# A change to a kernel

A Trainium2 kernel in raw Bass. Each change is traced through the code before it is run; then its result is given, and at the end why.

## The inputs

From the reference program:

~~~python
kernel_name = 'mk_sandwich_d1_jaxref_r4_6f48b5'
~~~

The reference program's inputs, by name, type and shape:

~~~text
L0_attn_x: float32 [4, 1024, 256]
L0_attn_w1: float32 [256, 256]
L0_attn_w2: float32 [256, 256]
L0_attn_w3: float32 [256, 256]
L0_attn_conv_w: float32 [256, 1, 3]
L0_attn_conv_b: float32 [256]
L0_attn_A_w: float32 [512, 256]
L0_attn_A_b: float32 [512]
L0_attn_B_w: float32 [512, 256]
L0_attn_B_b: float32 [512]
L0_attn_C_w: float32 [256, 512]
L0_attn_C_b: float32 [256]
L0_attn_D_w: float32 [256, 256]
L0_attn_D_b: float32 [256]
L0_attn_dl_w: float32 [512, 256]
L0_attn_dl_b: float32 [512]
L0_ffn_ln_gamma: float32 [256]
L0_ffn_ln_beta: float32 [256]
L0_ffn_router_w: float32 [256, 8]
L0_ffn_gate_up_w: float32 [8, 256, 2048]
L0_ffn_down_w: float32 [8, 1024, 256]
L0_ffn_shared_gate_up_w: float32 [256, 512]
L0_ffn_shared_down_w: float32 [256, 256]
~~~

## The kernel

This version passes the check below. Parts that the changes do not touch are left out, as marked.

~~~python
import concourse.bass as bass
from concourse import mybir
from contextlib import ExitStack
F32 = mybir.dt.float32
F32R = mybir.dt.float32r
I32 = mybir.dt.int32
ALU = mybir.AluOpType
ACT = mybir.ActivationFunctionType
AX = mybir.AxisListType
P = 128
B, L, D, H = 4, 1024, 256, 512
E, F, FS, K = 8, 1024, 256, 2
T = B * L
DC, HC, FC, SC = D // P, H // P, F // P, FS // P
HALF = 512
HT = HALF // P
LT = L // P
TT = T // P
EPS = 1e-5
CLIP = 10.0
LINEAR = 16.0
DL_AT, A_AT, B_AT = 0, DC * H, DC * 2 * H
C_AT = DC * 3 * H
DD_AT = C_AT + HC * D
W_COLS = DD_AT + DC * D
W1_AT, W2_AT, W3_AT = 0, DC * D, 2 * DC * D
RT_AT = 3 * DC * D
F_COLS = RT_AT + DC * E
SGU_AT, SDN_AT = 0, DC * 2 * FS
S_COLS = SDN_AT + SC * D
V_CW, V_CB = 0, 3 * DC
V_AB = V_CB + DC
V_BB, V_DLB = V_AB + HC, V_AB + 2 * HC
V_CDB = V_DLB + HC
V_G, V_BE = V_CDB + 2 * DC, V_CDB + 3 * DC
V_COLS = V_BE + DC
G = 256
GT = G // P
NG = (T * K + E * (G - 1)) // G
CW = 4 * P + D
MAXG = T // G + 1
CAP = T + G
ROW = D + 4
ID, CODE, SECOND, MORE = D, D + 1, D + 2, D + 3
SPARE = E * CAP
WB = E * FC // B
WS = 3
X_AT, H_AT, D_AT, R_AT = 16, 0, 16, 16
GUW = 2 * 4 * P
XS = 5
def mixer(nc, x, w_e, w_s, weights, full, consts, shared, xs_dram, x1_dram, acc_dram, fill, vec, ident,
          tok_id, pad, zeros, neg_half, tables, group_expert, group_change, group_row, group_code, out):
    with ExitStack() as ctx:
        def sb(name, shape, dt=F32):
            return ctx.enter_context(nc.sbuf_tensor(name, shape, dt))
        def sem(name):
            return ctx.enter_context(nc.semaphore(name))
        w_both = sb("w_both", [P, 2 * W_COLS + HALF // 8], F32R)
        xs_hi = sb("xs_hi", [P, DC, L], F32R)
        xs_lo = sb("xs_lo", [P, DC, L], F32R)
        h_hi = [sb(f"h_hi{i}", [P, HC, HALF], F32R) for i in range(2)]
        h_lo = [sb(f"h_lo{i}", [P, HC, HALF], F32R) for i in range(2)]
        x_in = sb("x_in", [P, LT, D])
        u = sb("u", [P, DC, L + 2])
# ... lines 65 to 102 left out
        both_flat = sb("both", [P, E * LT])
# ... lines 104 to 106 left out
        before = sb("before", [P, P])
# ... lines 108 to 112 left out
        ones = sb("ones", [P, HALF])
        w_hi, w_lo = w_both[:, 0:W_COLS], w_both[:, W_COLS:2 * W_COLS]
        start_row, limits, group_no, number = tables
        star = sb("star", [P, 3], I32)
# ... lines 117 to 125 left out
        banks = [ctx.enter_context(nc.psum_tensor(f"bank{i}", [P, HALF], F32)) for i in range(8)]
# ... lines 127 to 154 left out
        carried_a, carried_h = sem("carried_a"), sem("carried_h")
        h_hi_ready, h_lo_ready = sem("h_hi_ready"), sem("h_lo_ready")
        s_done, s_ready = sem("s_done"), sem("s_ready")
        g_done, g_ready, z_ready = sem("g_done"), sem("g_ready"), sem("z_ready")
# ... lines 159 to 169 left out
        def free(engine, what):
            if what == "x_ps":
                engine.wait_ge(yn_ready, 2 * B + 1)
            elif what == "gu_ps":
                engine.wait_ge(s_hid, 4 * B)
            elif what == "down_ps":
                engine.wait_ge(s_out, 4 * B)
                engine.wait_ge(slots_ready, B + 2)
            elif what == "xg":
                engine.wait_ge(s_done, 4 * B + 2)
                engine.wait_ge(cv_ready, 4 * B + 2)
            elif what == "gate":
                engine.wait_ge(xs_lo_ready, 4 * B)
                engine.wait_ge(plan_ready, 1)
            elif what == "x1":
                engine.wait_ge(x1_stored, 16 + 32 * B)
            elif what == "acc":
                engine.wait_ge(ends_cleared, 16 * (E + 2))
                for i in range(2):
                    for f in range(2):
                        engine.wait_ge(s_stored[i][f], 16 * sum(buf_of(k) == i for k in range(2 * B)))
        flat = lambda v: v.rearrange("p a b -> p (a b)")
        quad = lambda v: v.rearrange("p (a b c) -> p a b c", a=2, b=2)
        xs_flat = [flat(v[:, :, :]) for v in (xs_hi, xs_lo)]
        d_base = (FC - 2) * GUW + D_AT
        gu_ring = [w_both[:, f * GUW:(f + 1) * GUW] for f in range(FC - 2)] + [v[:, 0:GUW] for v in xs_flat]
        d_ring = [w_both[:, d_base + f * 2 * D:d_base + (f + 1) * 2 * D] for f in range(FC - 2)]
        d_ring += [v[:, GUW + D_AT:GUW + D_AT + 2 * D] for v in xs_flat]
        u_flat, cv_flat, x_flat = flat(u[:, :, :]), flat(cv[:, :, :]), flat(x_in[:, :, :])
        x_home = [flat(v[:, :, :])[:, X_AT:X_AT + 2 * DC * G] for v in h_hi]
        h_home = [flat(v[:, :, :])[:, H_AT:H_AT + 4 * G] for v in h_lo]
        by_tile = lambda v: v.rearrange("p (t d) -> p t d", d=D)
        acc = [by_tile(flat(xnt[:, k, :, :])) for k in range(XS)] + [by_tile(x_flat[:, k * TC * D:(k + 1) * TC * D]) for k in range(2)]
        acc += [by_tile(flat(s[:, :, :]))]
        x1 = [by_tile(flat(v[:, :, :])[:, k * TC * D:(k + 1) * TC * D]) for v in (e_raw, e_high) for k in range(2)]
        homes = (gu_ring, d_ring, quad(u_flat[:, R_AT:R_AT + 2 * GT * ROW]), quad(x_home[0]), quad(x_home[1]),
                 u_flat[:, R_AT + 2 * GT * ROW:R_AT + 2 * GT * ROW + DC * G].rearrange("p (c g) -> p c g", g=G),
                 cv_flat[:, 0:4 * G].rearrange("p (i g) -> p i g", g=G),
                 h_home[0].rearrange("p (i g) -> p i g", g=G), h_home[1].rearrange("p (i g) -> p i g", g=G),
                 quad(cv_flat[:, 4 * G:4 * G + 2 * GT * D]), acc, x1, flat(xr[:, :, :]))
        e_sync, e_gpsimd, e_tensor, e_scalar, e_vector = experts(
            nc, ctx, w_s, xs_dram, acc_dram, x1_dram, out, group_expert, group_change, group_row, group_code, vec, ident, neg_half,
            homes, banks, star, free)
        block = ctx.enter_context(nc.Block())
        raw_w = xnt[:, :, :, :].rearrange("p s c l -> p (s c l)")
        y_n = g[:, :, :].rearrange("p c l -> p (c l)").rearrange("p (t d) -> p t d", d=D)
        LINKS = 17 + 2 * K
        UNITS = [(half, j) for half in range(2) for j in range(HC)]
        NU = len(UNITS)
        xt = cv
        counts = banks[5][:, LT * E:(LT + 2) * E]
        hid = [t[:, :, :] for t in (h, delta)]
        sh = [[a_cum[:, :].rearrange("p (t d) -> p t d", d=D), bx[:, :].rearrange("p (t d) -> p t d", d=D)],
              [x_in[:, 0:2, :], x_in[:, 2:4, :]]]
        def round_of(b, half):
            return (b, 0, LT) if b < B - 1 else (b + half, half * HT, HT)
        def hid_of(k):
            return hid[0 if k < B - 1 else k % 2]
        def buf_of(k):
            return 0 if k < B - 1 else k % 2
        def sh_of(k):
            return sh[buf_of(k)]
        def used(k):
            return 16 * sum(buf_of(i) == buf_of(k) for i in range(k))
        ORDER = {
            "sync":
# ... lines 236 to 239 left out
                "n10/3 xr1/3 n11/3 rw/3 st1/3 n12/3 sh/3 n13/3 n14/3 n15/3 sh/4 sh/5 ww/3 sh/6",
            "tensor":
                "t0/0 t1/0 t2/0 t3/0 u0/0 u1/0 u2/0 u3/0 dl0/0 dl1/0 A0/0 A1/0 dl2/0 dl3/0 b0/0 A2/0 b1/0 A3/0 A4/0 dl4/0 dl5/0 "
                "b2/0 A5/0 dl6/0 b3/0 A6/0 dl7/0 b4/0 d0.0/0 d0.1/0 b5/0 A7/0 d0.2/0 d0.3/0 b6/0 b7/0 d0.4/0 d0.5/0 t0/1 t1/1 "
# ... lines 244 to 307 left out
        def run(name, stages):
            for word in ORDER[name].split():
                stage, b = word.split("/")
                kind = stage.rstrip("0123456789.")
                stages[kind](int(b), *(int(i) for i in stage[len(kind):].split(".") if i))
        def W(hi_lo, at, c, width, lo=0, n=P):
            return hi_lo[:, at + c * width + lo:at + c * width + lo + n]
        @block.sync
        def _(sp):
            rows_of_star, weights_of_star, other_groups = e_sync(sp)
            def load_x(b, half):
                sp.dma_start(x_in[:, half * HT:(half + 1) * HT, :], x[b, rows_of(half), :].rearrange("(t p) d -> p t d", p=P)
                             ).then_inc(x_loaded[half], 16)
            def passed(semaphore, value):
                sp.wait_ge(semaphore, value)
                sp.sem_inc(sp_seen, 1)
            def rows_of(half):
                return slice(half * HALF, (half + 1) * HALF)
            def load_xr(b, half):
                k = b * 2 + half
                passed(x1_stored, k * 16 + 16)
                passed(n2_ready, k + 1)
                sp.dma_start(xr[:, :, :], x[b, rows_of(half), :].rearrange("(t p) d -> p t d", p=P)).then_inc(xr_loaded, 16)
            def store_x1(b, half):
                passed(x1_ready, b * 2 + half + 1)
                sp.dma_start(x1_dram[b, rows_of(half), :].rearrange("(t p) d -> p t d", p=P), xr[:, :, :]).then_inc(x1_stored, 16)
            def store_shared(k):
                for f in range(2):
                    rows = slice(k * HALF + f * 2 * P, k * HALF + (f + 1) * 2 * P)
                    sp.wait_ge(s_out, 2 * k + f + 1)
                    sp.dma_start(acc_dram[rows, :].rearrange("(t p) d -> p t d", p=P), sh_of(k)[f]).then_inc(s_stored[buf_of(k)][f], 16)
            def load_raw(c):
                sp.dma_start(e_raw[:, c % WS, :], w_e[c // FC, c % FC, :, :]).then_inc(e_raw_loaded[c % WS], 16)
            def next_chunk(b, n):
                c = b * WB + n
                slot = c % WS
                ahead = c + WS - 1
                if ahead < B * WB:
                    if c > 0:
                        sp.wait_ge(e_stored[ahead % WS], ahead // WS * 32)
                    load_raw(ahead)
                sp.wait_ge(e_lo_made, b * WB + n + 1)
                to = w_s[b * 2 + n // FC, n % FC, :, :]
                sp.dma_start(to[:, 0:CW], e_high[:, slot, :]).then_inc(e_stored[slot], 16)
                sp.dma_start(to[:, CW:2 * CW], e_raw[:, slot, :]).then_inc(e_stored[slot], 16)
            def load_weights(to, at, src, chunks, loaded):
                sp.dma_start(to[:, at:at + chunks * src.shape[1]].rearrange("p (c n) -> p c n", c=chunks),
                             src.rearrange("(c p) n -> p c n", p=P)).then_inc(loaded, 16)
# ... lines 356 to 371 left out
            def spare_rows(b):
                sp.wait_ge(consts_made, 2)
                sp.dma_start(xs_dram[SPARE:SPARE + G, :].rearrange("(p m) d -> p (m d)", p=P), spare).then_inc(ends_cleared, 16)
                sp.wait_ge(start_made, 1)
                sp.dma_start(acc_dram[T:T + G, :].rearrange("(p m) d -> p (m d)", p=P), zeros[:, 0:GT * D]).then_inc(ends_cleared, 16)
            def next_x(b, half):
                passed(t1_done, (b - 1) * 4 + 2 * half + 2)
                load_x(b, half)
            def first_rows(b):
                sp.wait_ge(star_ready, 1)
                sp.wait_ge(cv_ready, 4 * B + 2)
                for half in range(2):
                    sp.wait_ge(scattered[half], (B - 1) * 16 * HT * K)
                rows_of_star(b)
                rows_of_star(b, 1)
            def first_weights(b):
                sp.wait_ge(s_done, 4 * B + 2)
                for i in range(WS):
                    sp.wait_ge(e_stored[i], 32 * ((B * WB - 1 - i) // WS + 1))
                weights_of_star()
# ... lines 392 to 404 left out
        def _(pe):
            first_turn, all_groups = e_tensor(pe)
            def product(out, hi, lo, x_hi, x_lo, first, last):
                nc.tensor.matmul(out, hi, x_hi, start=first, stop=False)
                nc.tensor.matmul(out, hi, x_lo, start=False, stop=False)
                return nc.tensor.matmul(out, lo, x_hi, start=False, stop=last)
            def full(out, w, x, first, last):
                return nc.tensor.matmul(out, w, x, start=first, stop=last)
# ... lines 413 to 424 left out
            def u_product(b, n):
                half, o = n // 2, n % 2
                cols = slice(half * HALF, (half + 1) * HALF)
                if b == 0 and n == 0:
                    pe.wait_ge(w_full_loaded[0], 16)
                pe.wait_ge(xt_ready, b * 4 + 2 * half + 2)
                for c in range(DC):
                    i = full(banks[n][:, :], W(w_full, W1_AT, c, D, o * P), xt[:, c, cols], c == 0, c == DC - 1)
                i.then_inc(u_done, 1)
            def unit_product(b, n, at, bank, done):
                half, j = UNITS[n]
                cols = slice(half * HALF, (half + 1) * HALF)
                if b == 0 and n == 0:
                    pe.wait_ge(w_lo_ready, at // (DC * H) + 1)
                for c in range(DC):
                    if n in (0, HC):
                        pe.wait_ge(xs_lo_ready, b * 4 + 2 * half + c + 1)
                    i = product(banks[bank][:, :], W(w_hi, at, c, H, j * P), W(w_lo, at, c, H, j * P),
                                xs_hi[:, c, cols], xs_lo[:, c, cols], c == 0, c == DC - 1)
                i.then_inc(done, 1)
            def dl_unit(b, n):
                if n == 0:
                    pe.wait_ge(u_copied, b * 4 + 4)
                if b > 0 and n < 2:
                    pe.wait_ge((s_clipped, s_hid)[n], 2 * b)
                pe.wait_ge(delta_ready, b * NU + n + 1)
                unit_product(b, n, DL_AT, n % 2, dl_done)
            def a_unit(b, n):
                if n == 0:
                    pe.wait_ge(u_copied, b * 4 + 4)
                if b > 0 and n < 2:
                    pe.wait_ge((s_clipped, s_hid)[n], 2 * b)
                pe.wait_ge(da_ready, b * NU + n + 1)
                unit_product(b, n, A_AT, 2 + n % 2, a_done)
            def b_unit(b, n):
                pe.wait_ge(bx_ready, b * NU + n + 2)
                if n == 0 and b > 0:
                    pe.wait_ge(s_out, 2 * b)
                unit_product(b, n, B_AT, 4, b_done)
            def d_stage(b, half, d):
# ... lines 465 to 508 left out
                if d in (7, 8):
                    c = d - 7
                    if c == 0:
                        pe.wait_ge(n2_ready, k + 2)
                        pe.wait_ge(slots_ready, b + 1 if b < B - 1 else b + half + 1)
                        if half == 1:
                            pe.wait_ge(xnt_ready, 2 * k)
# ... lines 516 to 532 left out
                if d == 11:
# ... lines 534 to 537 left out
                    nc.tensor.matmul(counts[:, 0:E], before[:, :], count[:, :], start=True, stop=True)
                    nc.tensor.matmul(counts[:, E:2 * E], ones[:, 0:P], count[:, :], start=True, stop=True).then_inc(counts_done, 1)
            def sh_gate(k, f):
                if f == 0:
# ... lines 542 to 552 left out
            def sh_down(k, f):
                pe.wait_ge(s_hid, 2 * k + 2)
                if k or f:
                    pe.wait_ge(s_out, 2 * k + f)
                for t in range(2):
                    toks = slice((2 * f + t) * P, (2 * f + t + 1) * P)
                    for c in range(SC):
                        i = full(banks[4][:, t * D:(t + 1) * D], hid_of(k)[:, c, toks], W(w_sh, SDN_AT, c, D, 0, D),
                                 c == 0, c == SC - 1)
                i.then_inc(sd_done, 1)
# ... lines 563 to 566 left out
        def _(act):
# ... lines 568 to 570 left out
            def take_table(wanted):
                if wanted == "exp_ln" and table[0] != wanted:
                    act.preload_act_table_set("natural_log_exp_and_others")
                table[0] = wanted
            def split_high(b, n):
                at, src, chunks = weights[n]
                cols = slice(at, at + chunks * src.shape[1])
                act.wait_ge(w_raw_loaded[n], 16)
                nc.scalar.activation(w_hi[:, cols], raw_w[:, cols], ACT.Copy).then_inc(w_hi_ready, 1)
            def normalise_x(b, half):
                act.wait_ge(rs_ready, 2 * b + half + 1)
                for t in range(half * HT, (half + 1) * HT):
                    i = nc.scalar.activation(x_in[:, t, :], x_in[:, t, :], ACT.Identity, bias=nm[:, t:t + 1],
                                             scale=rs[:, t:t + 1])
                i.then_inc(xn_ready, 1)
            def copy_xt(b, n):
                half, c = n // 2, n % 2
                if n == 0 and b > 0:
                    act.wait_ge(xs_lo_ready, b * 4)
                act.wait_ge(t1_done, b * 4 + n + 1)
                nc.scalar.activation(xt[:, c, half * HALF:(half + 1) * HALF], banks[n][:, :], ACT.Copy).then_inc(xt_ready, 1)
            def copy_u(b, n):
                half, o = n // 2, n % 2
                if n == 0:
                    act.wait_ge(cv_ready, b * 4 + 2)
                act.wait_ge(u_done, b * 4 + n + 1)
                nc.scalar.activation(u[:, o, 1 + half * HALF:1 + (half + 1) * HALF], banks[n][:, :], ACT.Copy).then_inc(u_copied, 1)
            def conv_middle(b, n):
                half, o = n // 2, n % 2
                if b == 0:
                    act.wait_ge(vec_loaded, 16)
                act.wait_ge(u_copied, b * 4 + 3 + o)
                nc.scalar.activation(cv[:, o, half * HALF:(half + 1) * HALF], u[:, o, 1 + half * HALF:1 + (half + 1) * HALF], ACT.Identity,
                                     bias=vec[:, V_CB + o:V_CB + o + 1],
                                     scale=vec[:, V_CW + 3 * o + 1:V_CW + 3 * o + 2]).then_inc(cv0_ready, 1)
            def silu_cv(b, n):
                cols = (slice(None), n % 2, slice(n // 2 * HALF, (n // 2 + 1) * HALF))
                take_table("silu")
                act.wait_ge(cv_ready, b * 4 + n + 3)
                nc.scalar.activation(cv[cols], cv[cols], ACT.Silu).then_inc(silu_ready, 1)
            def round_xs(b, n):
                cols = (slice(None), n % 2, slice(n // 2 * HALF, (n // 2 + 1) * HALF))
                act.wait_ge(silu_ready, b * 4 + n + 1)
                if b > 0:
                    act.wait_ge(s_done, 4 * b + 2)
                nc.scalar.activation(xs_hi[cols], cv[cols], ACT.Copy).then_inc(xs_hi_ready, 1)
            def below_unit(b, n):
                half, j = UNITS[n]
                if b == 0 and n == 0:
                    act.wait_ge(cdb_made, 1)
                act.wait_ge(dl_done, b * NU + n + 1)
                act.wait_ge(da_ready, b * NU + n + 1)
                nc.scalar.activation(delta[:, n % 2, :], banks[n % 2][:, :], ACT.Relu, bias=knee[:, j:j + 1],
                                     scale=-1.0).then_inc(below_ready, 1)
            def exp_unit(b, n):
                take_table("exp_ln")
                act.wait_ge(below_ready, b * NU + n + 1)
                nc.scalar.activation(delta[:, n % 2, :], delta[:, n % 2, :], ACT.Exp, bias=linear[:, 0:1],
                                     scale=-1.0).then_inc(exp_ready, 1)
            def ln_unit(b, n):
                take_table("exp_ln")
                act.wait_ge(exp_ready, b * NU + n + 1)
                nc.scalar.activation(delta[:, n % 2, :], delta[:, n % 2, :], ACT.Ln, bias=1.0).then_inc(ln_ready, 1)
            def decay_unit(b, n):
                take_table("exp_ln")
                act.wait_ge(da_ready, b * NU + n + 3)
                nc.scalar.activation(decay[:, n % 2, :], decay[:, n % 2, :], ACT.Exp, scale=-1.0).then_inc(abar_ready, 1)
            def round_h(b, n):
                half, j = UNITS[n]
                act.wait_ge(h_ready, b * NU + n + 1)
                nc.scalar.activation(h_hi[half][:, j, :], h[:, n % 2, :], ACT.Copy).then_inc(h_hi_ready, 1)
            def d_stage(b, half, d):
                k = b * 2 + half
                if d in (0, 1):
# ... lines 645 to 649 left out
                    act.wait_ge(s_done, 2 * k + o + 3)
                    nc.scalar.activation(s[:, o, :], banks[6 + o][:, :], ACT.Identity, bias=cdb[:, o:o + 1]).then_inc(s_ready, 1)
                if d in (2, 3):
                    o = d - 2
# ... lines 654 to 685 left out
            def w_stage(b, n):
                c = b * WB + n
                act.wait_ge(e_raw_loaded[c % WS], c // WS * 16 + 16)
                if c >= WS:
                    act.wait_ge(e_stored[c % WS], c // WS * 32)
                nc.scalar.activation(e_high[:, (b * WB + n) % WS, :].bitcast(F32R), e_raw[:, (b * WB + n) % WS, :], ACT.Copy).then_inc(e_hi_made, 1)
            def sh_silu(k, f):
                take_table("silu")
                act.wait_ge(s_clipped, 2 * k + f + 1)
                nc.scalar.activation(hid_of(k)[:, f, :], hid_of(k)[:, f, :], ACT.Silu).then_inc(s_silu, 1)
            def sh_copy(k, f):
                act.wait_ge(sd_done, 2 * k + f + 1)
                if used(k):
                    act.wait_ge(s_stored[buf_of(k)][f], used(k))
                nc.scalar.activation(sh_of(k)[f], banks[4][:, :].rearrange("p (t d) -> p t d", d=D), ACT.Copy).then_inc(s_out, 1)
            run("scalar", {"p": split_high, "N": normalise_x, "t": copy_xt, "u": copy_u, "c": conv_middle, "S": silu_cv, "r": round_xs,
                           "be": below_unit, "exp": exp_unit, "ln": ln_unit, "abar": decay_unit, "hi": round_h, "d": d_stage, "w": w_stage,
# ... lines 703 to 705 left out
        def _(dve):
# ... lines 707 to 719 left out
            def split_low(b, n):
                at, src, chunks = weights[n]
                cols = slice(at, at + chunks * src.shape[1])
                dve.wait_ge(w_hi_ready, n + 1)
                nc.vector.tensor_tensor(w_lo[:, cols], raw_w[:, cols], w_hi[:, cols], ALU.subtract).then_inc(w_lo_ready, 1)
            def bias_sum(b):
                dve.wait_ge(vec_loaded, 16)
                nc.vector.memset(linear[:, :], LINEAR)
                nc.vector.tensor_scalar(knee[:, :], vec[:, V_DLB:V_DLB + HC], -1.0, LINEAR, ALU.mult, ALU.add)
                nc.vector.tensor_tensor(cdb[:, :], vec[:, V_CDB:V_CDB + DC], vec[:, V_CDB + DC:V_CDB + 2 * DC],
                                        ALU.add).then_inc(cdb_made, 1)
            def x_moments(b, half):
                tiles = slice(half * HT, (half + 1) * HT)
                dve.wait_ge(x_loaded[half], b * 16 + 16)
                moments(lambda t: x_in[:, half * HT + t, :], st[:, tiles, :], mv[:, tiles, :], HT, x_order, b * 2 + half + 1,
                        a_aggr, b * 2 + half + 1, ve[:, tiles], 1.0, EPS, mv_ready)
# ... lines 736 to 747 left out
            def xs_remainder(b, n):
                cols = (slice(None), n % 2, slice(n // 2 * HALF, (n // 2 + 1) * HALF))
                dve.wait_ge(xs_hi_ready, b * 4 + n + 1)
                nc.vector.tensor_tensor(xs_lo[cols], cv[cols], xs_hi[cols], ALU.subtract).then_inc(xs_lo_ready, 1)
            def delta_unit(b, n):
                half, j = UNITS[n]
                dve.wait_ge(ln_ready, b * NU + n + 1)
                nc.vector.scalar_tensor_tensor(out=delta[:, n % 2, :], in0=banks[n % 2][:, :],
                                               scalar=vec[:, V_DLB + j:V_DLB + j + 1], in1=delta[:, n % 2, :],
                                               op0=ALU.add, op1=ALU.max).then_inc(delta_ready, 1)
            def da_unit(b, n):
                half, j = UNITS[n]
                dve.wait_ge(delta_ready, b * NU + n + 3)
                dve.wait_ge(a_done, b * NU + n + 1)
                if b * NU + n >= 2:
                    dve.wait_ge(acum_ready, b * NU + n - 1)
                nc.vector.scalar_tensor_tensor(out=decay[:, n % 2, :], in0=banks[2 + n % 2][:, :],
                                               scalar=vec[:, V_AB + j:V_AB + j + 1], in1=delta[:, n % 2, :],
                                               op0=ALU.add, op1=ALU.mult).then_inc(da_ready, 1)
            def acum_unit(b, n):
# ... lines 768 to 775 left out
                nc.vector.tensor_tensor_scan(a_cum[:, :], decay[:, n % 2, :], zeros[:, 0:HALF],
                                             1.0 if first else carry_a[:, j:j + 1], ALU.mult, ALU.add).then_inc(acum_ready, 1)
                if first:
                    dve.wait_ge(acum_ready, b * NU + n + 1)
                    nc.vector.tensor_copy(carry_a[:, j:j + 1], a_cum[:, HALF - 1:HALF]).then_inc(carried_a, 1)
            def bx_unit(b, n):
                half, j = UNITS[n]
                dve.wait_ge(acum_ready, b * NU + n + 1)
                dve.wait_ge(b_done, b * NU + n + 1)
                if b > 0 or n > 0:
                    dve.wait_ge(h_ready, b * NU + n)
                if n == 0 and b > 0:
                    dve.wait_ge(s_stored[0][1], 16 * b)
                nc.vector.scalar_tensor_tensor(out=bx[:, :], in0=banks[4][:, :],
                                               scalar=vec[:, V_BB + j:V_BB + j + 1], in1=a_cum[:, :],
                                               op0=ALU.add, op1=ALU.mult).then_inc(bx_ready, 1)
            def h_unit(b, n):
# ... lines 793 to 800 left out
                nc.vector.tensor_tensor_scan(h[:, n % 2, :], ones[:, 0:HALF], bx[:, :],
                                             0.0 if first else carry_h[:, j:j + 1], ALU.mult, ALU.add).then_inc(h_ready, 1)
                if first:
                    dve.wait_ge(h_ready, b * NU + n + 1)
# ... lines 805 to 828 left out
                def link(i, step):
                    i.then_inc(route_steps, 1)
                    dve.wait_ge(route_steps, r * LINKS + step + 2)
                def wide(v):
                    return v.unsqueeze(2).to_broadcast([P, n, E])
# ... lines 834 to 857 left out
                    def share(i, step):
                        i.then_inc(meta_done, 1)
                        dve.wait_ge(meta_done, r * 3 + step)
# ... lines 861 to 902 left out
            def w_stage(b, n):
                dve.wait_ge(e_hi_made, b * WB + n + 1)
                nc.vector.tensor_tensor(e_raw[:, (b * WB + n) % WS, :], e_raw[:, (b * WB + n) % WS, :], e_high[:, (b * WB + n) % WS, :],
                                        ALU.subtract).then_inc(e_lo_made, 1)
            def sh_clip(k, f):
                dve.wait_ge(sg_done, 2 * k + f + 1)
                if buf_of(k) == 0:
                    dve.wait_ge(h_lo_ready, min(k + 1, B) * NU + 2)
                else:
                    dve.wait_ge(da_ready, B * NU + 2)
                if k >= 1:
                    dve.wait_ge(sd_done, 2 * k if k < B else 2 * k - 2)
                nc.vector.tensor_scalar(hid_of(k)[:, f, :], banks[2 * f][:, :], CLIP, -CLIP,
                                        ALU.min, ALU.max).then_inc(s_clipped, 1)
            def sh_times(k, f):
                dve.wait_ge(s_silu, 2 * k + f + 1)
                dve.wait_ge(su_done, 2 * k + f + 1)
                nc.vector.tensor_tensor(hid_of(k)[:, f, :], banks[2 * f + 1][:, :], hid_of(k)[:, f, :],
                                        ALU.mult).then_inc(s_hid, 1)
            def fullest(b):
                def chosen(i, step):
                    i.then_inc(star_steps, 1)
                    dve.wait_ge(star_steps, step)
# ... lines 926 to 941 left out
            def planned(i):
                n[0] += 1
                i.then_inc(steps, 1)
                dve.wait_ge(steps, n[0])
# ... lines 946 to 981 left out
        def _(pool):
            all_groups = e_gpsimd(pool)
            def root(rs, var, nm, minus_mean, order, count, ready):
                nc.gpsimd.tensor_tensor(rs, var, neg_half[:, 0:rs.shape[1]], ALU.pow).then_inc(order, 1)
                pool.wait_ge(order, count)
                nc.gpsimd.tensor_tensor(nm, minus_mean, rs, ALU.mult).then_inc(ready, 1)
# ... lines 988 to 999 left out
            def x_root(b, half):
                tiles = slice(half * HT, (half + 1) * HT)
                pool.wait_ge(mv_ready, 2 * b + half + 1)
                root(rs[:, tiles], ve[:, tiles], nm[:, tiles], mv[:, tiles, 0], root_a, 2 * b + half + 1, rs_ready)
            def h_remainder(b, n):
                half, j = UNITS[n]
                pool.wait_ge(h_hi_ready, b * NU + n + 1)
                nc.gpsimd.tensor_tensor(h_lo[half][:, j, :], h[:, n % 2, :], h_hi[half][:, j, :],
                                        ALU.subtract).then_inc(h_lo_ready, 1)
            def d_stage(b, half, d):
# ... lines 1010 to 1016 left out
                if d >= 12:
# ... lines 1018 to 1021 left out
                    for m in range(K):
                        nc.gpsimd.indirect_dma_start(
                            out=xs_dram, out_offset=bass.IndirectOffsetOnAxis(ap=slot_now[:, half, t, m:m + 1], axis=0),
                            in_=n2[:, half, t, :], in_offset=None).then_inc(scattered[half], 16)
            nc.gpsimd.memset(ident[:, :], 0.0)
            nc.gpsimd.memset(before[:, :], 1.0).then_inc(before_set, 1)
            pool.wait_ge(before_set, 1)
            nc.gpsimd.affine_select(out=ident[:, :], in_=ident[:, :], compare_op=ALU.not_equal, fill=1.0,
                                    base=0, pattern=[[-1, P]], channel_multiplier=1).then_inc(consts_made, 1)
            nc.gpsimd.affine_select(out=before[:, :], in_=before[:, :], compare_op=ALU.is_gt, fill=0.0,
# ... lines 1032 to 1039 left out
TC = 4
NC = TT // TC
def token_rows(dram):
    return dram.rearrange("b l d -> (b l) d").rearrange("(c t p) d -> c p t d", t=TC, p=P)
def experts(nc, ctx, w_s, xs_dram, acc_dram, x1_dram, out, group_expert, group_change, group_row, group_code, vec, ident, neg_half,
            homes, banks, star, free):
    def sb(name, shape, dt=F32):
        return ctx.enter_context(nc.sbuf_tensor(name, shape, dt))
    def sem(name):
        return ctx.enter_context(nc.semaphore(name))
    LAG = 3
    w_gu, w_d, rows, xg_hi, xg_lo, xg_f, gate, hg_hi, hg_lo, y, acc, x1, small = homes
    gu_hi, gu_lo = [part[:, 0:4 * P] for part in w_gu], [part[:, 4 * P:8 * P] for part in w_gu]
    d_hi, d_lo = [part[:, 0:D] for part in w_d], [part[:, D:2 * D] for part in w_d]
    ids = sb("ids", [P, 2, GT], I32)
    part = sb("part", [P, GT])
    share = sb("share", [P, 2, GT])
    meta_steps, meta_ready, seen = sem("meta_steps"), sem("meta_ready"), sem("waits_seen")
    cells = NC * TC
    st = small[:, 0:6 * cells].rearrange("p (c t k) -> p c t k", c=NC, k=6)
    mv = small[:, 6 * cells:8 * cells].rearrange("p (c t k) -> p c t k", c=NC, k=2)
    ve, rs, nm = [small[:, (8 + i) * cells:(9 + i) * cells].rearrange("p (c t) -> p c t", c=NC) for i in range(3)]
    acc_loaded = [sem(f"f_loaded{c}") for c in range(NC)]
    order, aggregated, moments = sem("f_order"), sem("f_aggregated"), sem("f_moments")
    rooted, rs_ready, normed = sem("f_rooted"), sem("f_rs_ready"), sem("f_normed")
    x1_moved, out_added = sem("x1_moved"), sem("out_added")
    sum_ready, sum_stored = sem("sum_ready"), sem("sum_stored")
    gu_ps, down_ps, x_ps = banks[0:2], [banks[2:4], banks[4:6]], banks[6]
    loaded = [sem(f"chunk_loaded{f}") for f in range(FC)]
    rows_loaded = [sem(f"x_rows_loaded{i}") for i in range(2)]
    x_turned, x_hi_ready, x_f_ready, x_lo_ready = sem("x_turned"), sem("x_hi_ready"), sem("x_f_ready"), sem("x_lo_ready")
    gu_done, down_done = sem("e_gu_done"), sem("e_down_done")
    clipped, silu_ready, h_ready = sem("e_clipped"), sem("e_silu"), sem("e_h_ready")
    h_hi_ready, h_lo_ready, y_ready = sem("e_h_hi"), sem("e_h_lo"), sem("e_y_ready")
    y_added = [sem(f"y_added{i}") for i in range(2)]
    def groups(eng, turn):
        turn(0, 0)
        with eng.Fori(0, (NG - 1) // 2) as i:
            for k in range(2):
                turn(i * 2 + 1 + k, 1 - k)
    assert NG % 2 == 1
    def sync(sp):
        def load_rows(g, par):
            row = sp.value_load(group_row[0:1, bass.ds(g, 1)], min_val=0, max_val=SPARE)
            sp.dma_start(rows[:, par, :, :], xs_dram[bass.ds(row, G), :].rearrange("(t p) d -> p t d", p=P)
                         ).then_inc(rows_loaded[par], 16)
        halves = lambda v: v.bitcast(F32).rearrange("p (h c) -> p h c", h=2)
        def chunk_parts(e, f):
            split = w_s[e, f, :, :].rearrange("p (h c) -> p h c", h=2)
            return split[:, :, 0:4 * P], split[:, :, 4 * P:CW]
        def load_chunk(g, f, e, new):
            sp.wait_ge(down_done, g * FC + f + 1)
            gu, d = chunk_parts(e, f)
            sp.dma_start(halves(w_gu[f]), gu, cond=new).then_inc(loaded[f], 16)
            sp.dma_start(halves(w_d[f]), d, cond=new).then_inc(loaded[f], 16)
        def turn(g, par):
            e = sp.value_load(group_expert[0:1, bass.ds(g, 1)], min_val=0, max_val=E - 1)
            new = sp.value_load(group_change[0:1, bass.ds(g, 1)], min_val=0, max_val=1)
            for f in range(FC):
                load_chunk(g, f, e, new)
                if f == 1:
                    if not (isinstance(g, int) and g == 0):
                        sp.wait_ge(x_turned, g * DC + DC)
                        sp.wait_ge(meta_ready, g)
                    load_rows(g + 1, 1 - par)
        def first_rows(b, par=0):
            row = sp.value_load(star[0:1, 1 + par:2 + par], min_val=0, max_val=SPARE)
            sp.dma_start(rows[:, par, :, :], xs_dram[bass.ds(row, G), :].rearrange("(t p) d -> p t d", p=P)
                         ).then_inc(rows_loaded[par], 16)
        def first_weights():
            e = sp.value_load(star[0:1, 0:1], min_val=0, max_val=E - 1)
            for f in range(FC):
                gu, d = chunk_parts(e, f)
                sp.dma_start(halves(w_gu[f]), gu).then_inc(loaded[f], 16)
                sp.dma_start(halves(w_d[f]), d).then_inc(loaded[f], 16)
        def others():
            def move_x1(c):
                if c % 2 == 0:
                    sp.dma_start(token_rows(out)[c, :, :, :], token_rows(x1_dram)[c, :, :, :]).then_inc(x1_moved, 16)
                else:
                    sp.dma_start(x1[c // 2], token_rows(x1_dram)[c, :, :, :]).then_inc(x1_moved, 16)
            sp.wait_ge(x_turned, 2 * DC)
            sp.wait_ge(meta_ready, 1)
            load_rows(2, 0)
# ... lines 1124 to 1144 left out
    def gpsimd(pool):
        def add_y(g, par):
            pool.wait_ge(y_ready, g + 3)
            if not (isinstance(g, int) and g == 0):
                pool.wait_ge(y_added[1 - par], (g_half(g, par) + par) * 16 * GT)
            pool.sem_inc(seen, 1)
            for t in range(GT):
                nc.gpsimd.indirect_dma_start(
                    out=acc_dram, out_offset=bass.IndirectOffsetOnAxis(ap=ids[:, par, t:t + 1], axis=0),
                    in_=y[:, par, t, :], in_offset=None, compute_op=ALU.add).then_inc(y_added[par], 16)
        def rest():
            free(pool, "acc")
            groups(pool, add_y)
            def root(c):
                pool.wait_ge(moments, c + 1)
                nc.gpsimd.tensor_tensor(rs[:, c, :], ve[:, c, :], neg_half[:, 0:TC], ALU.pow).then_inc(rooted, 1)
                pool.wait_ge(rooted, c + 1)
                nc.gpsimd.tensor_tensor(nm[:, c, :], mv[:, c, :, 0], rs[:, c, :], ALU.mult).then_inc(rs_ready, 1)
            def add_out(c):
                if c == 0:
                    pool.wait_ge(x1_moved, 16 * NC)
                pool.wait_ge(normed, c + 1)
                nc.gpsimd.dma_start(token_rows(out)[c, :, :, :], acc[c], accum_op=ALU.add).then_inc(out_added, 16)
            root(0)
            root(1)
            for c in range(2, NC):
                root(c)
                if c % 2 == 0:
                    add_out(c - 2)
            add_out(NC - 2)
        return rest
    def tensor(pe):
        def turn_rows(g, par, c):
            if c == 0:
                pe.wait_ge(rows_loaded[par], (g_half(g, par)) * 16 + 16)
                if isinstance(g, int) and g == 0:
                    free(pe, "x_ps")
            pe.wait_ge(x_f_ready, g * DC + c + 1)
            for t in range(GT):
                i = nc.tensor.transpose(x_ps[:, t * P:(t + 1) * P], rows[:, par, t, c * P:(c + 1) * P], ident[:, :])
            i.then_inc(x_turned, 1)
        def gate_up(g, par, f):
            pe.wait_ge(loaded[f], 32 if isinstance(g, int) and g == 0 else g * 32)
            if f == 0:
                pe.wait_ge(x_lo_ready, g * DC + DC)
            pe.wait_ge(h_ready, g * FC + f + 1)
            for m, at in enumerate((0, 2 * P)):
                out = gu_ps[f % 2][:, m * G:(m + 1) * G]
                for c in range(DC):
                    cols = slice(at + c * P, at + (c + 1) * P)
                    nc.tensor.matmul(out, gu_hi[f][:, cols], xg_hi[:, par, c, :], start=c == 0, stop=False)
                    nc.tensor.matmul(out, gu_hi[f][:, cols], xg_lo[:, par, c, :], start=False, stop=False)
                    i = nc.tensor.matmul(out, gu_lo[f][:, cols], xg_hi[:, par, c, :], start=False, stop=c == DC - 1)
            i.then_inc(gu_done, 1)
        def down(g, par, f):
            pe.wait_ge(h_lo_ready, g * FC + f + 1)
            if f == 0:
                pe.wait_ge(y_ready, g + 1)
            for t in range(GT):
                toks = slice(t * P, (t + 1) * P)
                out = down_ps[par][t][:, 0:D]
                nc.tensor.matmul(out, hg_hi[:, f % 4, toks], d_hi[f], start=f == 0, stop=False)
                nc.tensor.matmul(out, hg_hi[:, f % 4, toks], d_lo[f], start=False, stop=False)
                i = nc.tensor.matmul(out, hg_lo[:, f % 4, toks], d_hi[f], start=False, stop=f == FC - 1)
            i.then_inc(down_done, 1)
        def turn(g, par):
            for f in range(FC):
                gate_up(g, par, f)
                if f >= LAG:
                    down(g, par, f - LAG)
                elif not (isinstance(g, int) and g == 0):
                    down(g - 1, 1 - par, FC + f - LAG)
                if f in (1, 4):
                    turn_rows(g + 1, 1 - par, (f - 1) // 3)
        def first_turn(b, c):
            turn_rows(0, 0, c)
        def rest():
            free(pe, "gu_ps")
            turn(0, 0)
            free(pe, "down_ps")
            with pe.Fori(0, (NG - 1) // 2) as i:
                for k in range(2):
                    turn(i * 2 + 1 + k, 1 - k)
            for f in range(FC - LAG, FC):
                down(NG - 1, (NG - 1) % 2, f)
        return first_turn, rest
    def scalar(act):
        def rows_hi(g, par, c):
            act.wait_ge(x_turned, g * DC + c + 1)
            nc.scalar.activation(xg_hi[:, par, c, :], x_ps[:, 0:G], ACT.Identity,
                                 bias=vec[:, V_BE + c:V_BE + c + 1],
                                 scale=vec[:, V_G + c:V_G + c + 1]).then_inc(x_hi_ready, 1)
            nc.scalar.activation(xg_f[:, c, :], x_ps[:, 0:G], ACT.Identity,
                                 bias=vec[:, V_BE + c:V_BE + c + 1],
                                 scale=vec[:, V_G + c:V_G + c + 1]).then_inc(x_f_ready, 1)
        def h_high(g, f):
            act.wait_ge(h_ready, g * FC + f + 1 + 2)
            nc.scalar.activation(hg_hi[:, f % 4, :], gate[:, f % 4, :], ACT.Copy).then_inc(h_hi_ready, 1)
        def turn(g, par):
            for f in range(FC):
                if f >= 1:
                    h_high(g, f - 1)
                elif not (isinstance(g, int) and g == 0):
                    h_high(g - 1, FC - 1)
                act.wait_ge(clipped, g * FC + f + 1)
                nc.scalar.activation(gate[:, f % 4, :], gate[:, f % 4, :], ACT.Silu).then_inc(silu_ready, 1)
                if f in (2, 5):
                    rows_hi(g + 1, 1 - par, (f - 2) // 3)
        def first_hi(b, c):
            if c == 0:
                free(act, "xg")
            rows_hi(0, 0, c)
        def rest():
            act.sem_inc(down_done, FC)
            groups(act, turn)
            h_high(NG - 1, FC - 1)
            for c in range(NC):
                act.wait_ge(rs_ready, c + 1)
                for t in range(TC):
                    i = nc.scalar.activation(acc[c][:, t, :], acc[c][:, t, :], ACT.Identity, bias=nm[:, c, t:t + 1],
                                             scale=rs[:, c, t:t + 1])
                i.then_inc(normed, 1)
        return first_hi, rest
    def vector(dve):
        def rows_lo(g, par, c):
            dve.wait_ge(x_f_ready, g * DC + c + 2)
            nc.vector.tensor_tensor(xg_lo[:, par, c, :], xg_f[:, c, :], xg_hi[:, par, c, :],
                                    ALU.subtract).then_inc(x_lo_ready, 1)
        def copy_y(g, par):
            dve.wait_ge(down_done, (g + 1) * FC + FC)
            for t in range(GT):
                i = nc.vector.tensor_scalar(y[:, par, t, :], down_ps[par][t][:, 0:D], share[:, par, t:t + 1], None, ALU.mult)
            i.then_inc(y_ready, 1)
        def weigh(g, par):
            meta = lambda at: rows[:, par, :, at:at + 1].rearrange("p t k -> p (t k)")
            dve.wait_ge(rows_loaded[par], g_half(g, par) * 16 + 16)
            if not (isinstance(g, int) and g < 2):
                dve.wait_ge(y_added[par], g_half(g, par) * 16 * GT)
            nc.vector.scalar_tensor_tensor(out=part[:, :], in0=meta(CODE), scalar=group_code[:, bass.ds(g, 1)],
                                           in1=meta(MORE), op0=ALU.is_equal, op1=ALU.mult).then_inc(meta_steps, 1)
            nc.vector.tensor_copy(ids[:, par, :], meta(ID).bitcast(I32))
            dve.wait_ge(meta_steps, g + 1)
            nc.vector.tensor_tensor(share[:, par, :], part[:, :], meta(SECOND), ALU.add).then_inc(meta_ready, 1)
        def h_low(g, f):
            dve.wait_ge(h_hi_ready, g * FC + f + 1)
            nc.vector.tensor_tensor(hg_lo[:, f % 4, :], gate[:, f % 4, :], hg_hi[:, f % 4, :],
                                    ALU.subtract).then_inc(h_lo_ready, 1)
        def turn(g, par):
            for f in range(FC):
                dve.wait_ge(gu_done, g * FC + f + 1)
                nc.vector.tensor_scalar(gate[:, f % 4, :], gu_ps[f % 2][:, 0:G], CLIP, -CLIP,
                                        ALU.min, ALU.max).then_inc(clipped, 1)
                if f >= 1:
                    h_low(g, f - 1)
                elif not (isinstance(g, int) and g == 0):
                    h_low(g - 1, FC - 1)
                dve.wait_ge(silu_ready, g * FC + f + 1)
                nc.vector.tensor_tensor(gate[:, f % 4, :], gu_ps[f % 2][:, G:2 * G], gate[:, f % 4, :],
                                        ALU.mult).then_inc(h_ready, 1)
                if f == 2:
                    weigh(g, par)
                if f == LAG and not (isinstance(g, int) and g == 0):
                    copy_y(g - 1, 1 - par)
                if f in (3, 6):
                    rows_lo(g + 1, 1 - par, (f - 3) // 3)
        def seeds():
            dve.sem_inc(x_f_ready, 1)
            dve.sem_inc(h_ready, 2)
            dve.sem_inc(y_ready, 2)
        def first_lo(b, c):
            rows_lo(0, 0, c)
        def rest():
            free(dve, "gate")
            groups(dve, turn)
            h_low(NG - 1, FC - 1)
            copy_y(NG - 1, 0)
            def moments_of(c):
                dve.wait_ge(acc_loaded[c], 16)
                for t in range(TC):
                    i = nc.vector.bn_stats(st[:, c, t, :], acc[c][:, t, :])
                i.then_inc(order, 1)
                dve.wait_ge(order, c + 1)
                dve.sem_inc(seen, 1)
                for t in range(TC):
                    i = nc.vector.bn_aggr(mv[:, c, t, :], st[:, c, t, :])
                i.then_inc(aggregated, 1)
                dve.wait_ge(aggregated, c + 1)
                nc.vector.tensor_scalar(mv[:, c, :, 0], mv[:, c, :, 0], -1.0, None, ALU.mult)
                nc.vector.tensor_scalar(ve[:, c, :], mv[:, c, :, 1], 1.0, EPS, ALU.mult, ALU.add).then_inc(moments, 1)
            def add_x1(c):
                if c == 1:
                    dve.wait_ge(x1_moved, 16 * NC)
                dve.wait_ge(normed, c + 1)
                nc.vector.tensor_tensor(acc[c], acc[c], x1[c // 2], ALU.add).then_inc(sum_ready, 1)
            for c in range(NC):
                moments_of(c)
                if c % 2 == 1 and c > 1:
                    add_x1(c - 2)
            add_x1(NC - 1)
        return seeds, first_lo, rest
    return sync, gpsimd, tensor, scalar, vector
def g_half(g, par):
    if isinstance(g, int):
        return g // 2
    return (g - par) // 2
def program(nc, d, out):
    scratch = lambda name, shape: nc.dram_tensor(name, shape, F32, kind="Internal").ap()
# ... lines 1352 to 1355 left out
    with ExitStack() as ctx:
        def sb(name, shape, dt=F32):
            return ctx.enter_context(nc.sbuf_tensor(name, shape, dt))
# ... lines 1359 to 1367 left out
        fill = sb("fill", [P, E])
        ident = sb("ident", [P, P])
        neg_half = sb("neg_half", [P, LT])
        mixer(nc, d["x"], d["w_e"], w_s,
# ... lines 1372 to 1374 left out
              d["vecs"], [(SGU_AT, d["sgu"], DC), (SDN_AT, d["sdn"], SC)], xs_dram, x1_dram, acc_dram,
              fill, vec, ident, tok_id, pad, zeros, neg_half, tables,
              group_expert, group_change, group_row, group_code, out)
def kernel(**inputs):
# ... lines 1379 to 1393 left out
    d = {k: nc.dram_tensor(k, v.shape, mybir.dt.from_np(v.dtype), kind="ExternalInput").ap() for k, v in arrays.items()}
    out = nc.dram_tensor("out", (B, L, D), F32, kind="ExternalOutput").ap()
# ... lines 1396 to 1398 left out
~~~

## The check

Each version is built for the chip and then run in the instruction-level simulator with its race detector on. The run must end, and the outputs must be finite and agree with the reference within bounds. A version can fail by a data race, a semaphore race, a deadlock, NaN or inf, wrong values, a read of memory that it has not written, or a refusal by the build. The simulator fills memory that was never written with NaN and refuses most reads of bytes that still belong to an earlier tile. The race detector takes semaphore waits and drains, with what follows from them, as order. Queue order serves between TensorE's matmuls and transposes, except in the row-tile case below; on another engine it does not order a compute instruction's write after an earlier compute instruction's read, whatever the distance. It also counts as data races, when nothing orders them, two engines on one PSUM bank and 32-partition quadrant, reads included; two matmuls from different row tiles of one tiling mode into one bank and quadrant; and two Pool instructions in which different Q7 cores both read or both write the same 16 partitions, the cores being counted from each operand's start partition. A wait on an engine's compute instruction covers its earlier compute instructions. Most reads of SBUF or PSUM bytes last written under another tensor's name are refused, padding included.

## Change 1, to the kernel above

~~~diff
--- before.py
+++ after.py
@@ -45,7 +45,7 @@
 SPARE = E * CAP
 WB = E * FC // B
 WS = 3
-X_AT, H_AT, D_AT, R_AT = 16, 0, 16, 16
+X_AT, D_AT, H_AT, R_AT = 48, [48, 48, 48, 48, 48, 48, 48, 0], [0, 0, 0, 0, 0, 0, 0, 16], 0
 GUW = 2 * 4 * P
 XS = 5
 def mixer(nc, x, w_e, w_s, weights, full, consts, shared, xs_dram, x1_dram, acc_dram, fill, vec, ident,
@@ -191,13 +191,13 @@
         flat = lambda v: v.rearrange("p a b -> p (a b)")
         quad = lambda v: v.rearrange("p (a b c) -> p a b c", a=2, b=2)
         xs_flat = [flat(v[:, :, :]) for v in (xs_hi, xs_lo)]
-        d_base = (FC - 2) * GUW + D_AT
         gu_ring = [w_both[:, f * GUW:(f + 1) * GUW] for f in range(FC - 2)] + [v[:, 0:GUW] for v in xs_flat]
-        d_ring = [w_both[:, d_base + f * 2 * D:d_base + (f + 1) * 2 * D] for f in range(FC - 2)]
-        d_ring += [v[:, GUW + D_AT:GUW + D_AT + 2 * D] for v in xs_flat]
+        d_from = [(FC - 2) * GUW + f * 2 * D + D_AT[f] for f in range(FC - 2)] + [GUW + at for at in D_AT[FC - 2:]]
+        d_ring = [v[:, at:at + 2 * D] for v, at in zip([w_both] * (FC - 2) + xs_flat, d_from)]
         u_flat, cv_flat, x_flat = flat(u[:, :, :]), flat(cv[:, :, :]), flat(x_in[:, :, :])
         x_home = [flat(v[:, :, :])[:, X_AT:X_AT + 2 * DC * G] for v in h_hi]
-        h_home = [flat(v[:, :, :])[:, H_AT:H_AT + 4 * G] for v in h_lo]
+        h_from = [f % 4 * (G + HALF // 8) + H_AT[f] for f in range(FC)]
+        h_home = [[flat(v[:, :, :])[:, at:at + G] for at in h_from] for v in h_lo]
         by_tile = lambda v: v.rearrange("p (t d) -> p t d", d=D)
         acc = [by_tile(flat(xnt[:, k, :, :])) for k in range(XS)] + [by_tile(x_flat[:, k * TC * D:(k + 1) * TC * D]) for k in range(2)]
         acc += [by_tile(flat(s[:, :, :]))]
@@ -205,7 +205,7 @@
         homes = (gu_ring, d_ring, quad(u_flat[:, R_AT:R_AT + 2 * GT * ROW]), quad(x_home[0]), quad(x_home[1]),
                  u_flat[:, R_AT + 2 * GT * ROW:R_AT + 2 * GT * ROW + DC * G].rearrange("p (c g) -> p c g", g=G),
                  cv_flat[:, 0:4 * G].rearrange("p (i g) -> p i g", g=G),
-                 h_home[0].rearrange("p (i g) -> p i g", g=G), h_home[1].rearrange("p (i g) -> p i g", g=G),
+                 h_home[0], h_home[1],
                  quad(cv_flat[:, 4 * G:4 * G + 2 * GT * D]), acc, x1, flat(xr[:, :, :]))
         e_sync, e_gpsimd, e_tensor, e_scalar, e_vector = experts(
             nc, ctx, w_s, xs_dram, acc_dram, x1_dram, out, group_expert, group_change, group_row, group_code, vec, ident, neg_half,
@@ -1064,7 +1064,8 @@
     rooted, rs_ready, normed = sem("f_rooted"), sem("f_rs_ready"), sem("f_normed")
     x1_moved, out_added = sem("x1_moved"), sem("out_added")
     sum_ready, sum_stored = sem("sum_ready"), sem("sum_stored")
-    gu_ps, down_ps, x_ps = banks[0:2], [banks[2:4], banks[4:6]], banks[6]
+    gu_ps, down_ps = banks[0:2], [banks[2:4], banks[4:6]]
+    x_ps = [banks[6][:, c * G:(c + 1) * G] for c in range(DC)]
     loaded = [sem(f"chunk_loaded{f}") for f in range(FC)]
     rows_loaded = [sem(f"x_rows_loaded{i}") for i in range(2)]
     x_turned, x_hi_ready, x_f_ready, x_lo_ready = sem("x_turned"), sem("x_hi_ready"), sem("x_f_ready"), sem("x_lo_ready")
@@ -1179,9 +1180,9 @@
                 pe.wait_ge(rows_loaded[par], (g_half(g, par)) * 16 + 16)
                 if isinstance(g, int) and g == 0:
                     free(pe, "x_ps")
-            pe.wait_ge(x_f_ready, g * DC + c + 1)
+            pe.wait_ge(x_f_ready, g * DC + 1)
             for t in range(GT):
-                i = nc.tensor.transpose(x_ps[:, t * P:(t + 1) * P], rows[:, par, t, c * P:(c + 1) * P], ident[:, :])
+                i = nc.tensor.transpose(x_ps[c][:, t * P:(t + 1) * P], rows[:, par, t, c * P:(c + 1) * P], ident[:, :])
             i.then_inc(x_turned, 1)
         def gate_up(g, par, f):
             pe.wait_ge(loaded[f], 32 if isinstance(g, int) and g == 0 else g * 32)
@@ -1203,9 +1204,9 @@
             for t in range(GT):
                 toks = slice(t * P, (t + 1) * P)
                 out = down_ps[par][t][:, 0:D]
-                nc.tensor.matmul(out, hg_hi[:, f % 4, toks], d_hi[f], start=f == 0, stop=False)
-                nc.tensor.matmul(out, hg_hi[:, f % 4, toks], d_lo[f], start=False, stop=False)
-                i = nc.tensor.matmul(out, hg_lo[:, f % 4, toks], d_hi[f], start=False, stop=f == FC - 1)
+                nc.tensor.matmul(out, hg_hi[f][:, toks], d_hi[f], start=f == 0, stop=False)
+                nc.tensor.matmul(out, hg_hi[f][:, toks], d_lo[f], start=False, stop=False)
+                i = nc.tensor.matmul(out, hg_lo[f][:, toks], d_hi[f], start=False, stop=f == FC - 1)
             i.then_inc(down_done, 1)
         def turn(g, par):
             for f in range(FC):
@@ -1214,8 +1215,9 @@
                     down(g, par, f - LAG)
                 elif not (isinstance(g, int) and g == 0):
                     down(g - 1, 1 - par, FC + f - LAG)
-                if f in (1, 4):
-                    turn_rows(g + 1, 1 - par, (f - 1) // 3)
+                if f == 1:
+                    for c in range(DC):
+                        turn_rows(g + 1, 1 - par, c)
         def first_turn(b, c):
             turn_rows(0, 0, c)
         def rest():
@@ -1231,15 +1233,15 @@
     def scalar(act):
         def rows_hi(g, par, c):
             act.wait_ge(x_turned, g * DC + c + 1)
-            nc.scalar.activation(xg_hi[:, par, c, :], x_ps[:, 0:G], ACT.Identity,
+            nc.scalar.activation(xg_hi[:, par, c, :], x_ps[c], ACT.Identity,
                                  bias=vec[:, V_BE + c:V_BE + c + 1],
                                  scale=vec[:, V_G + c:V_G + c + 1]).then_inc(x_hi_ready, 1)
-            nc.scalar.activation(xg_f[:, c, :], x_ps[:, 0:G], ACT.Identity,
+            nc.scalar.activation(xg_f[:, c, :], x_ps[c], ACT.Identity,
                                  bias=vec[:, V_BE + c:V_BE + c + 1],
                                  scale=vec[:, V_G + c:V_G + c + 1]).then_inc(x_f_ready, 1)
         def h_high(g, f):
             act.wait_ge(h_ready, g * FC + f + 1 + 2)
-            nc.scalar.activation(hg_hi[:, f % 4, :], gate[:, f % 4, :], ACT.Copy).then_inc(h_hi_ready, 1)
+            nc.scalar.activation(hg_hi[f], gate[:, f % 4, :], ACT.Copy).then_inc(h_hi_ready, 1)
         def turn(g, par):
             for f in range(FC):
                 if f >= 1:
@@ -1287,7 +1289,7 @@
             nc.vector.tensor_tensor(share[:, par, :], part[:, :], meta(SECOND), ALU.add).then_inc(meta_ready, 1)
         def h_low(g, f):
             dve.wait_ge(h_hi_ready, g * FC + f + 1)
-            nc.vector.tensor_tensor(hg_lo[:, f % 4, :], gate[:, f % 4, :], hg_hi[:, f % 4, :],
+            nc.vector.tensor_tensor(hg_lo[f], gate[:, f % 4, :], hg_hi[f],
                                     ALU.subtract).then_inc(h_lo_ready, 1)
         def turn(g, par):
             for f in range(FC):
~~~

### Trace

1. The diff, in order.
 - Constants: X_AT 16→48, R_AT 16→0; D_AT and H_AT become lists of 8.
 - `d_ring`: per-chunk start columns in w_both, xs_hi, xs_lo.
 - `h_home`: two lists of 8 slices of h_lo[0] and h_lo[1], with a stride of 320 columns.
 - `homes`: passes those lists as hg_hi and hg_lo.
 - `x_ps`: two 256-column halves of banks[6].
 - `turn_rows`: waits for `x_f_ready` at `g * DC + 1` for both c and writes `x_ps[c]`.
 - `down`, `h_high`, `h_low`: index `hg_*[f]`.
 - PE `turn`: both `turn_rows` calls move to f == 1.
 - `rows_hi`: reads `x_ps[c]`.

2. Bounds of `d_ring`. C_AT = 3072, DD_AT = 4096, W_COLS = 4608, so w_both has 9216 + 64 = 9280 columns. Chunk f starts at 6144 + 512f + 48; chunk 5 ends at 8752 + 512 = 9264, inside. Chunk 6 is xs_hi 1072..1584 and chunk 7 is xs_lo 1024..1536, both below 2048. The gate/up parts end at 6144 and 1024, so nothing overlaps. The first DMA into them waits for `s_done` at 4B+2 = 18. With `s_done, 2 * k + o + 3`, k = 7 and o = 1 give 18, the last s product. Earlier PE reads of w_both and xs are covered. Closed.

3. Bounds of `h_home`. h_lo has 2048 columns. f = 0..3 start at 0, 320, 640, 960; f = 4..6 start at 0, 320, 640; f = 7 starts at 976 and ends at 1232. Only chunks with equal f % 4 overlap. The slices are [P, 256] F32R, so `hg_hi[f][:, toks]` is a legal [128, 128] operand, and `gate[:, f % 4, :]` matches them in shape.

4. Can `h_high(g,7)` overwrite what `down(g,3)` still reads, now that the two ranges are skewed by 16? It waits for `h_ready` 8g+10. With the seed of 2, that is the multiply of f = 7, which follows `gu_done` 8g+8. PE issued `gate_up(7)` after `down(g, 3)`, which ran at f = 6. The wait on PE covers it. The next group's f = 3 against the old f = 7: `down(g,7)` runs in turn g+1 at f = 2, before `gate_up(g+1,3)`. `h_low` follows `h_high`. Closed. At the first trip, `gate_up(0,0)` follows all earlier PE reads of h_lo in queue order, so columns 1024..1232 are free too.

5. X_AT = 48: 48..1072 of h_hi, inside 2048. The first writer, `rows_hi(0,0,0)`, has `free(act, "xg")` with `s_done` 18, after the last product over h_hi. The DVE write of xg_lo follows through `x_f_ready`. Pool's reads of h_hi in `h_remainder` precede h_lo, which the same products need; part of that wait is in omitted d_stage lines. Closed on what is printed.

6. R_AT = 0: rows take 4·260 = 1040 columns (0..1040) and xg_f takes 1040..1552, inside u's 2052. Column 0 is new. It is the left border element of u[:, 0, :]. Does a late conv read still need it? `first_rows` waits for `cv_ready` 4B+2 = 18; silu_cv's `b * 4 + n + 3` gives 18 for b = 3, n = 3, so the last convolution is behind it. The old range 16..1056 already held borders 1025 and 1026, which need the same protection. conv_sides is partly hidden, but the same wait serves. The meta columns 256..259 move with their rows, and all bytes stay under the name u.

7. Bank 6 in the loop. PE transposes c = 0 and c = 1 at f = 1 of turn g, and ACT reads c = 0 at f = 2. `x_turned` 2(g+1)+1 alone leaves the c = 1 transposes open against that read, and the Trainium skill's PSUM page states that two engines on one bank and quadrant collide even at disjoint columns. Another wait stands in front on ACT: `act.wait_ge(clipped, g * FC + f + 1)` with f = 2. That clip waited for `gu_done` 8g+3, from `gate_up(g,2)`, issued on PE after both transposes. So both are complete. The c = 1 read comes at f = 5, later still.

8. Reuse of bank 6. Turn g waits for `x_f_ready` 2(g+1)+1. With the seed of 1 this means both reads of group g, and ACT made the last of them at f = 5 of turn g-1. For g = 0 the value is 3: both first reads. For the last turn g = NG-1 = 70 (NG = (8192+2040)//256 = 39 by arithmetic, so the last turn is g = 38) the value is 79, met after group 38's two reads. A start on c = 1 clears has_written bits, not data, so c = 0 survives; no transpose accumulates.

9. Does the earlier c = 1 transpose deadlock? `rows_loaded` was already awaited at f = 1 for c = 0, so no new DMA is needed. Sync's load of rows g+1 needs `x_turned` 2g+2 and `meta_ready` g, both from turn g-1. `x_f_ready` needs ACT's f = 5 of turn g-1, which needs `clipped` of f = 5, from `gate_up(g-1,5)`, already issued. No cycle. The refill of rows waits for all turns of the group it replaces, so earlier turning is harmless.

10. The first turn. `turn_rows(0,0,1)` used to wait for `x_f_ready` 2, i.e. ACT's reads of c = 0. Now it waits for 1, the seed. `rows_hi(0,0,0)` waits for `x_turned` 1, `s_done` and `cv_ready`; none of these covers the c = 1 transposes. In the old program ACT's read of c = 0 could not depend on c = 1, so the only closure is a PE stage between the two `first_turn` calls that waits for an ACT result issued after `first_hi` 0. The PE stages still to run near there (d stages, sh_gate, sh_down through `s_hid` and `s_out`) do wait on ACT results, directly or through DVE. Their places in ORDER are in lines left out and cannot be settled here. This remains the open risk: adjacent words there mean a collision on bank 6.

11. The rest. `xg_f[:, c, :]` and the `rows_lo` waits keep their counts: `g * DC + c + 2` still matches one ACT increment per chunk plus the seed. Increments of `x_turned` stay at two per group, so sync's `2 * DC` holds.

12. Weighing. Ranges, counts and reuse all close. In the loop the riskiest new access, ACT reading half 0 of bank 6 beside PE writing half 1, is closed by the `clipped` wait at f = 2. The one weak place is the same pair in the first turn, where only the hidden stage order can separate them; if it does not, a bank conflict is reported. The intervening waits on ACT results are plausible, so a pass is forecast with modest confidence, and a data race is the alternative.

Verdict before the run: it passes the check (chance of passing: 57 in 100).

### Result

The version failed with a data race.

~~~text
PsumBankConflict: PSUM bank conflict (core 0): PE WRITE(bank6) and the earlier Activation READ(bank6) both use PSUM bank 6, partitions 0-31, and nothing orders them: the earlier instruction is Activation instruction #478 and engine PE is only synchronized with Activation instructions through #474.
Prior Instruction I-6247 : ACT Activation out=[dt.float32@u_set+1040:[[2052, 128], [1, 256]]] in=[dt.float32@bank6_set:[[512, 128], [1, 256]], dt.float32@vec_set+26:[[28, 128], [1, 1]], dt.float32@vec_set+24:[[28, 128], [1, 1]], 0] func=ActivationFunctionType.Identity  update:S[x_f_ready]++1
Current Instruction I-4519 :  PE Matmult wait:S[x_f_ready]>=1 out=[dt.float32@bank6_set+256:[[512, 128], [1, 128]]] in=[dt.float32@ident_set:[[128, 128], [1, 128]], dt.float32@u_set+128:[[2052, 128], [1, 128]]] start_tensor_calc=True stop_tensor_calc=True is_transpose=True tile_size=(128, 128) tile_position=(0, 0) 
~~~

## Trying a fix

Step 10 names this collision. PE Matmult I-4519, at `bank6_set+256`, is a `c = 1` transpose of `turn_rows(0, 0, 1)` and waits only for the seed, `x_f_ready` 1. Activation #478 is the `xg_f` read for `c = 0`; it raises that count to 2.

~~~diff
--- before.py
+++ after.py
@@ -1181,5 +1181,5 @@
                 if isinstance(g, int) and g == 0:
                     free(pe, "x_ps")
-            pe.wait_ge(x_f_ready, g * DC + 1)
+            pe.wait_ge(x_f_ready, c + 1 if isinstance(g, int) and g == 0 else g * DC + 1)
             for t in range(GT):
                 i = nc.tensor.transpose(x_ps[c][:, t * P:(t + 1) * P], rows[:, par, t, c * P:(c + 1) * P], ident[:, :])
~~~

For group 0 the waits become 1 and 2, so both first reads by ACT precede the `c = 1` transposes. Those reads need only `x_turned` 1, so no cycle arises. Later groups keep `g * DC + 1`, where the `clipped` wait orders ACT behind both transposes. No count or space total changes. The remaining risk is a second fault in the moved homes whose earlier users lie in left-out lines; their printed guards hold, so a pass is likely. Chance of passing: 88 in 100.

The patched version passed the check.

The pass bears out the cause; the patched version was not run on a chip. The patch cures the fault and keeps the rest of the change. For group 0 it restores the values that `g * DC + c + 1` gave before the change; the overlap of the `c = 1` transposes with ACT's `c = 0` reads that it removes was the fault itself. The same wait could stand in `first_turn`. The forecast's "need only `x_turned` 1" is false: `free(act, "xg")` also asks for `s_done` and `cv_ready`.

## Why change 1 failed

The deciding rule is the checker's: two engines on one PSUM bank and quadrant need order. Before the change, `g * DC + c + 1` gave it. The Trainium skill's PSUM page agrees for the chip: a TensorE write and a ScalarE read that overlap in time there raise `PSUM_COLLISION`, even at disjoint columns, and the read mostly gets wrong data. A chip is exposed to this harm.

The trace in hindsight. Step 10 found the exact pair and the lost wait ("Now it waits for 1, the seed"), then left it open. Step 12 turned that into a pass because "The intervening waits on ACT results are plausible". No such wait was shown.

The printed evidence pointed the other way: `g * DC + c + 1` gave exactly that order, the diff lowered it to a value that `seeds` supplies, and `first_turn` adds no wait of its own. A removed order with no printed replacement should have ranked as the leading fault.

Step 1 says that both `turn_rows` calls move to f == 1; the `c = 0` call was already there, and only the `c = 1` call moved, from f == 4. Step 8 also writes "NG-1 = 70". The formula gives 10232 // 256 = 39, so the last turn is g = 38; its value of 79 is right. Steps 7 and 8 hold for the loop, where the awaited value includes both reads of the previous group, but neither covers the turning of group 0. The patched version leaves those loop waits as the change set them, and it passed.

To carry over. When a PSUM bank is split into halves and a wait is relaxed to match, check the first trip apart from the loop: subtract the seed from the awaited value and see whether any read of the other half remains covered. Disjoint columns of one bank in the same 32-partition quadrant still need order between any two of PE, ACT and DVE.
